# A change to a kernel

A Trainium2 kernel in raw Bass. Each change is traced through the code before it is run; then its result is given, and at the end why.

## The inputs

The reference program's inputs, by name, type and shape:

~~~text
x: float32 [4, 256, 256]
ctx_1024: float32 [4, 256, 128]
g_xattn: float32 [1]
g_ffn: float32 [1]
L0_xattn_in_proj_w: float32 [256, 128]
L0_xattn_conv_w: float32 [256, 4]
L0_xattn_conv_b: float32 [256]
L0_xattn_x_proj_w: float32 [40, 256]
L0_xattn_dt_proj_w: float32 [256, 8]
L0_xattn_dt_proj_b: float32 [256]
L0_xattn_A_log: float32 [256, 16]
L0_xattn_D: float32 [256]
L0_ffn_w_gate: float32 [1024, 256]
L0_ffn_w_up: float32 [1024, 256]
L0_ffn_w_down: float32 [256, 1024]
~~~

## The kernel

This version passes the check below. Parts that the changes do not touch are left out, as marked.

~~~python
import math
from contextlib import ExitStack
import concourse.bass as bass
from concourse import mybir
F32 = mybir.dt.float32
BF16 = mybir.dt.bfloat16
ALU = mybir.AluOpType
ACT = mybir.ActivationFunctionType
AX = mybir.AxisListType
P = 128
B, L, E = 4, 256, 256
DM, DS, DR, DC = 128, 16, 8, 4
I = 1024
HALF = E // P
LC = L // P
NI = I // P
NB = 2
# ... lines 18 to 24 left out
QB = 128.0
MAGIC = 1.5 * 2.0 ** 23
FOLDS = NI.bit_length() - 1
DVE_COLS = 88
DT0 = 96
class Chain:
    def __init__(self, sem, per_batch):
        self.sem, self.per_batch = sem, per_batch
# ... lines 33 to 35 left out
    def __call__(self, ins):
        self.count += 1
        ins.then_inc(self.sem, 1)
        self.eng.wait_ge(self.sem, self.base + self.count)
    def end(self):
        assert self.count == self.per_batch, (self.count, self.per_batch)
def gated_ssm_ffn(nc, x, ctx_1024, g_xattn, g_ffn, in_proj_w, conv_w, conv_b, x_proj_w, dt_proj_w, dt_proj_b,
                  A_log, D, w_gate, w_up, w_down, ident, hadamard, out):
    stack = ExitStack()
    with stack:
        def sb(name, shape, dt=F32):
            return stack.enter_context(nc.sbuf_tensor(name, shape, dt))
        def sem(name):
            return stack.enter_context(nc.semaphore(name))
# ... lines 50 to 75 left out
        zero_c = sb("zero_c", [P, 1])
# ... lines 77 to 119 left out
        qT = sb("qT", [P, HALF, L], BF16)
        wnat = sb("wnat", [P, 3, 2 * I])
        wq = sb("wq", [P, 3, 2 * I], BF16)
        wT = sb("wT", [P, 3, 2 * I], BF16)
        hT = sb("hT", [P, LC, NI, P])
        wsum = sb("wsum", [P, 3])
# ... lines 126 to 128 left out
        inter = wnat[:, 0].rearrange("p (t n) -> p t n", t=LC)
        had2 = wnat[:, 2, 0:4 * P].rearrange("p (j i c) -> p j i c", j=2, i=2)
        fold = wnat[:, 1].rearrange("p (t n) -> p t n", t=LC)
        sg = wq[:, 0:2].rearrange("p m n -> p (m n)").bitcast(F32).rearrange("p (t n) -> p t n", t=LC)
# ... lines 133 to 136 left out
        q2 = wq[:, 2].rearrange("p (t n) -> p t n", t=LC)
        q2T = sb("q2T", [P, LC, NI, P], BF16)
# ... lines 139 to 143 left out
        X = stack.enter_context(nc.psum_tensor("X", [P, 512], F32))[:]
# ... lines 145 to 147 left out
        wgT = wT[:, 0].rearrange("p (h i) -> p h i", h=HALF)
        wuT = wT[:, 1].rearrange("p (h i) -> p h i", h=HALF)
        wdT = wT[:, 2].rearrange("p (a o) -> p a o", a=NI)
        ld_consts, ld_ctx0, ld_inw, ld_taps, ld_small, ld_ctx, ld_x, ld_had, ld_gate = (
            sem(n) for n in ("ld_consts", "ld_ctx0", "ld_inw", "ld_taps", "ld_small", "ld_ctx", "ld_x", "ld_had",
                             "ld_gate"))
        ld_conv, ld_w = sem("ld_conv"), [sem(f"ld_w{i}") for i in range(3)]
        zeroed, consts, decay_zeroed = sem("zeroed"), sem("consts"), sem("decay_zeroed")
        pe_setup, act_setup, dve_setup = sem("pe_setup"), sem("act_setup"), sem("dve_setup")
        act_gate, dve_aneg, dve_consts = sem("act_gate"), sem("dve_aneg"), sem("dve_consts")
        dve_stat1, act_r1, dve_r1 = sem("dve_stat1"), sem("act_r1"), sem("dve_r1")
        wabs_done, pe_wsum, dve_winv, pool_wt, dve_wq, pe_wT, dve_wT = (
            sem(n) for n in ("wabs_done", "pe_wsum", "dve_winv", "pool_wt", "dve_wq", "pe_wT", "dve_wT"))
        act_tap, dve_conv, dve_drive = sem("act_tap"), sem("dve_conv"), sem("dve_drive")
        had_built, dve_fold, pool_fold_last = sem("had_built"), sem("dve_fold"), sem("pool_fold_last")
        pe_B, act_B, act_decay, pool_drive, dve_scan, pe_C, dve_prod, pe_acc = (
            sem(n) for n in ("pe_B", "act_B", "act_decay", "pool_drive", "dve_scan", "pe_C", "dve_prod", "pe_acc"))
        pe_xin, dve_inwk, act_conv, act_u, pe_xdbl, dve_split, act_dtlo, pe_draw = (
            sem(n) for n in ("pe_xin", "dve_inwk", "act_conv", "act_u", "pe_xdbl", "dve_split", "act_dtlo", "pe_draw"))
        act_spread, act_sp, delta_ready, du_ready, pool_zn, act_sz, pe_szT, act_szT, pe_y, dve_x2 = (
            sem(n) for n in ("act_spread", "act_sp", "delta_ready", "du_ready", "pool_zn", "act_sz", "pe_szT", "act_szT",
                             "pe_y", "dve_x2"))
# ... lines 170 to 179 stand in the diff
        dve_front_link = Chain(sem("dve_front_link"), 3)
        dve_once = sem("dve_once")
        act_r2_link = Chain(sem("act_r2_link"), 1)
        act_sp_link = Chain(sem("act_sp_link"), 1)
        pool_stage = sem("pool_stage")
        dve_split_link = Chain(sem("dve_split_link"), 1)
        dve_gs, dve_dq = sem("dve_gs"), sem("dve_dq")
        dve_ln_link = Chain(sem("dve_ln_link"), 6)
        dve_sc_link = Chain(sem("dve_sc_link"), 2)
        block = stack.enter_context(nc.Block())
        def front_bank(n):
            return bank4 if n < 2 else X
        def dt_bank(n):
            return bank5 if n == 0 else front_bank(n)
        def transform_bank(f, t):
            return BC if (f, t) in ((B - 2, 1), (B - 1, 0)) else UP
        def q2_bank(f, t):
            return (bank4 if t == 0 else X) if f < B - 2 else (X if (f, t) == (B - 1, 1) else PY[:])
        def down_bank(f, t):
            return bank5 if f < B - 2 and t == 0 else q2_bank(f, t)
        def drives_before(m):
            return m - DVE_DRIVES
# ... lines 202 to 219 left out
        def fold_last(t, eng, ops, cols, done):
            eng.wait_ge(dve_mul, LC * (B - 1) + t + 1)
            for i in range(FOLDS):
                src, dst = ((inter, fold), (fold, inter))[i % 2]
                src, dst = (v[:, t].rearrange("p (g s w c) -> p g s w c", s=2, w=NI >> (i + 1), c=P)[:, :, :, :, cols]
# ... lines 225 to 230 left out
        def _(sp):
# ... lines 232 to 241 left out
            sp.dma_start(wnat[:, 0].rearrange("p (a h) -> p a h", a=NI),
                         w_gate.rearrange("(a p) h -> p a h", p=P)).then_inc(ld_w[0], 16)
            sp.dma_start(xs[:].rearrange("p b c d -> p (b c) d"), tiles(x)).then_inc(ld_x, 16)
            sp.dma_start(wnat[:, 1].rearrange("p (a h) -> p a h", a=NI),
                         w_up.rearrange("(a p) h -> p a h", p=P)).then_inc(ld_w[1], 16)
            sp.dma_start(wnat[:, 2].rearrange("p (o i) -> p o i", o=HALF),
                         w_down.rearrange("(o p) i -> p o i", p=P)).then_inc(ld_w[2], 16)
            sp.dma_start(had[:], hadamard).then_inc(ld_had, 16)
            for b in range(B):
                for t in range(LC):
                    sp.wait_ge(dve_out, LC * b + t + 1)
# ... lines 253 to 256 left out
        def _(pe):
# ... lines 258 to 327 left out
                    for n in range(NB):
                        for c in range(LC):
                            last = nc.tensor.matmul(PY[:, E * c + P * h:E * c + P * (h + 1)],
                                                    prod[:, g % RING, h, n, P * c:P * (c + 1)], id32[:],
                                                    is_transpose=True, start=(j == 0 and h == n == c == 0), stop=False,
                                                    skip_group_check=True)
                last.then_inc(pe_acc, 1)
                if j == STEPS - 1:
                    pe.wait_ge(pool_diag, 1)
                    for h in range(HALF):
                        for c in range(LC):
                            last = nc.tensor.matmul(PY[:, E * c + P * h:E * c + P * (h + 1)],
                                                    u[:, b % 3, h, P * c:P * (c + 1)], diag[:, h],
                                                    start=False, stop=(h == HALF - 1 and c == LC - 1),
                                                    skip_group_check=True)
                    last.then_inc(pe_y, 1)
            def in_proj(n, halves=range(HALF)):
                if n == 1:
                    pe.wait_ge(act_setup, 4)
                    pe.wait_ge(dve_split, n)
                    pe.wait_ge(act_high0, n)
                    pe.wait_ge(act_dtlo, n)
# ... lines 350 to 356 stand in the diff
                                                inwT[:, DC - 1 - d, P * h:P * (h + 1)], ctxT[:, n, 0:L - d],
                                                start=(d == 0), stop=(d == DC - 1))
                if h == HALF - 1:
                    last.then_inc(pe_xin, 1)
            def x_dbl(n):
                pe.wait_ge(act_u, n + 1)
                if n == 0:
                    pe.wait_ge(act_setup, 1)
                if n >= 2:
                    pe.wait_ge(act_conv, n - 1)
                if n >= 4:
                    pe.wait_ge(dve_out, LC * (n - 3))
                for h in range(HALF):
                    last = nc.tensor.matmul(front_bank(n)[0:DT0 + DR, 0:L], xpwT[:, h, :], u[:, n % 3, h, :],
                                            start=(h == 0), stop=(h == HALF - 1))
                last.then_inc(pe_xdbl, 1)
            def dt_proj(n):
                pe.wait_ge(act_dtlo, n + 1)
                if n == 0:
                    pe.wait_ge(act_setup, 2)
                else:
                    pe.wait_ge(dve_split, n + 1)
# ... lines 379 to 381 left out
                                            dtlo[DT0:DT0 + DR, :], start=True, stop=True)
                last.then_inc(pe_draw, 1)
            def gate_T(k):
                pe.wait_ge(act_sz, k + 1)
                if k >= 1 and k + 1 < B:
                    pe.wait_ge(act_spread, k + 2)
                if k + 1 == B:
                    pe.wait_ge(dve_out, LC * (k - 2))
                for h in range(HALF):
                    for c in range(LC):
                        last = nc.tensor.transpose((bank5 if k == 0 else X)[:, E * c + P * h:E * c + P * (h + 1)],
                                                   sz[:, h, P * c:P * (c + 1)], id32[:])
                last.then_inc(pe_szT, 1)
            def tokens_T(f):
                pe.wait_ge(dve_q, f + 1)
                if f + 1 < B:
                    pe.wait_ge(act_szT, f + 2)
                else:
                    pe.wait_ge(dve_out, LC * (f - 1))
                for c in range(LC):
                    for h in range(HALF):
                        last = nc.tensor.transpose(X.bitcast(BF16)[:, L * h + P * c:L * h + P * (c + 1)],
# ... lines 404 to 410 stand in the diff
                    pe.wait_ge(act_szT, 1)
                elif t == 0 and f < B - 1:
                    pe.wait_ge(dve_out, LC * (f - 1) + 1)
                elif t == 0:
                    pe.wait_ge(act_tp, LC * f)
                elif 0 < f < B - 1:
                    pe.wait_ge(act_tq, LC * f)
                elif f == B - 1:
                    pe.wait_ge(act_tq, LC * f - 1)
                tokens_by(f, t, wgT, pe_gate)
            def up(f, t):
                pe.wait_ge(act_sg, LC * f + t + 1)
                tokens_by(f, t, wuT, pe_up)
            def tokens_by(f, t, w, done):
                for i in range(2):
                    for h in range(HALF):
                        last = nc.tensor.matmul((GP, UP)[t][:, 512 * i:512 * (i + 1)], qT[:, h, P * t:P * (t + 1)],
                                                w[:, h, 512 * i:512 * (i + 1)],
                                                start=(h == 0), stop=(h == HALF - 1))
                last.then_inc(done, 1)
            def inter_T(f, t):
                if f < B - 1:
                    pe.wait_ge(pool_fold, LC * f + t + 1)
# ... lines 434 to 436 left out
                if t == 1:
                    pe.wait_ge(act_tp, LC * f + 1)
                src = inter if f < B - 1 else fold
                for a in range(NI):
                    last = nc.tensor.transpose(GP[:, P * a:P * (a + 1)], src[:, t, P * a:P * (a + 1)], id32[:])
                last.then_inc(pe_tp, 1)
            def hadamard_mm(f, t):
                pe.wait_ge(act_tp, LC * f + t + 1)
# ... lines 445 to 448 left out
                    pe.wait_ge(dve_prod, B * STEPS)
                elif (f, t) == (B - 1, 0):
                    pe.wait_ge(act_tq, LC * f)
                elif f == B - 1:
                    pe.wait_ge(dve_mul, LC * f + 2)
                elif t == 0:
                    pe.wait_ge(dve_mul, LC * f + 2)
                else:
                    pe.wait_ge(act_tq, LC * f + 1)
                dst = transform_bank(f, t)
                for a in range(NI):
                    if f < B - 1:
                        last = nc.tensor.matmul(dst[:, E * (a // 2):E * (a // 2 + 1)], hT[:, t, a, :],
                                                had2[:, a % 2].rearrange("p i c -> p (i c)"),
                                                start=(a % 2 == 0), stop=(a % 2 == 1))
                    else:
                        last = nc.tensor.matmul(dst[:, P * a:P * (a + 1)], hT[:, t, a, :], had2[:, 0, 0],
                                                start=True, stop=True)
                last.then_inc(pe_h, 1)
            def q2_T(f, t):
                pe.wait_ge(dve_q2, LC * f + t + 1)
# ... lines 470 to 476 stand in the diff
                    pe.wait_ge(dve_x2, B)
# ... lines 478 to 490 stand in the diff
                last.then_inc(pe_dn, 1)
            def weight_sum():
                pe.wait_ge(wabs_done, 3)
                pe.wait_ge(act_setup, 3)
                nc.tensor.matmul(bank7[:, 0:3], onesf[:], wsum[:], start=True, stop=True).then_inc(pe_wsum, 1)
            def weight_T(i):
                m, part = divmod(i, 2)
                pe.wait_ge(dve_wq, m + 1)
                if i == 0:
                    pe.wait_ge(dve_winv, 1)
                if i >= 2:
                    pe.wait_ge(dve_wT, i - 1)
                bk = (bank7 if i % 2 == 0 else bank6).bitcast(BF16)
                for k in range(8):
                    if m < 2:
                        blk = wq[:, m].rearrange("p (a h c) -> p h a c", a=NI, h=HALF)[:, part, k, :]
                    else:
                        a, oh = 4 * part + k // 2, k % 2
                        blk = wq[:, m].rearrange("p (o a c) -> p o a c", o=HALF, a=NI)[:, oh, a, :]
                    last = nc.tensor.transpose(bk[:, P * k:P * (k + 1)], blk, id16[:])
                last.then_inc(pe_wT, 1)
# ... lines 512 to 526 left out
            for k in range(B):
                p, f, n = k - 2, k - 1, k + 2
                old, new, front = p >= 0, f >= 0, n < B
                for s in range(STEPS):
                    g = STEPS * k + s
                    if s == 2:
                        if old:
# ... lines 534 to 536 left out
                    if s == 3:
                        if new:
                            tokens_T(f)
                    if s == 5:
                        if new:
                            gate(f, 1)
                    if s == 6:
                        if k == 0:
                            weight_T(4)
                        if old:
# ... lines 547 to 558 left out
                    if s == 2:
                        if old:
                            q2_T(p, 0)
                            hadamard_mm(p, 1)
                    if s == 4:
                        if new:
                            gate(f, 0)
                    if s == 5:
                        if new:
# ... lines 568 to 570 left out
                    if s == 6:
                        if new:
# ... lines 573 to 576 left out
                    if s == 0:
                        if old:
                            hadamard_mm(p, 0)
                    if s == 2:
                        if old:
# ... lines 582 to 589 left out
                    if s == 4:
                        if k == 0:
                            weight_T(1)
                        if old:
# ... lines 594 to 599 left out
                    if s == 7:
                        if front:
                            dt_proj(n)
                        if new:
# ... lines 604 to 626 left out
        def _(act):
# ... lines 628 to 633 left out
            def copy_B(m):
# ... lines 635 to 639 left out
                nc.scalar.copy(Bs[:, m % RING], PB.rearrange("p (n l) -> p n l", n=NB)).then_inc(act_B, 1)
            def decays(m):
# ... lines 642 to 645 left out
                for h in range(HALF):
                    for n in range(NB):
                        last = nc.scalar.activation(decay[:, m % RING, h, n, 1:L], delta[:, b % 2, h, 1:L], ACT.Exp,
                                                    bias=zero_c[:], scale=aneg[:, h, NB * j + n:NB * j + n + 1])
                last.then_inc(act_decay, 1)
            def conv_out(n):
                act.wait_ge(pe_xin, n + 1)
                act.wait_ge(act_u, n)
                for h in range(HALF):
                    last = nc.scalar.activation(conv[:, h, :], X[:, L * h:L * (h + 1)], ACT.Identity, bias=cb[:, h:h + 1])
                last.then_inc(act_conv, 1)
            def silu_u(n):
                if n == 1:
                    act.wait_ge(pe_xin, n + 1)
                    for h in range(HALF):
                        last = nc.scalar.activation(u[:, n, h], bank4[:, L * h:L * (h + 1)], ACT.Silu, bias=cb[:, h:h + 1])
                    last.then_inc(act_u, 1)
                else:
# ... lines 664 to 667 left out
                    nc.scalar.activation(u[:, n % 3], conv[:], ACT.Silu, bias=zero_c[:]).then_inc(act_u, 1)
            def silu_z(n):
# ... lines 670 to 672 left out
                nc.scalar.activation(sz[:], zn[:], ACT.Silu, bias=zero_c[:]).then_inc(act_sz, 1)
            def high_pieces(n):
# ... lines 675 to 677 left out
                nc.scalar.copy(high[:], front_bank(n)[0:2 * 2 * DS, 0:L]).then_inc(act_high, 1)
                nc.scalar.copy(bc3[4 * DS:6 * DS, n], front_bank(n)[4 * DS:6 * DS, 0:L]).then_inc(act_high0, 1)
            def dt_rows(n):
                act.wait_ge(pe_xdbl, n + 1)
                nc.scalar.copy(dtlo[DT0:DT0 + DR, :], front_bank(n)[DT0:DT0 + DR, 0:L]).then_inc(act_dtlo, 1)
            def softplus(n):
# ... lines 684 to 687 left out
                for h in range(HALF):
                    v = dt_bank(n)[:, L * h:L * (h + 1)]
                    nc.scalar.activation(spr[:, h], v, ACT.Relu, bias=dtb[:, h:h + 1])
                    last = nc.scalar.activation(spa[:, h], v, ACT.Abs, bias=dtb[:, h:h + 1])
                last.then_inc(act_spread, 1)
                act.wait_ge(act_spread, n + 1)
                link(nc.scalar.activation(spe[:], spa[:], ACT.Exp, bias=zero_c[:], scale=-1.0))
                nc.scalar.activation(spl[:], spe[:], ACT.Ln, bias=one_c[:]).then_inc(act_sp, 1)
                link.end()
            def gate_out(k):
# ... lines 698 to 700 left out
                nc.scalar.activation(szT[:], (bank5 if k == 0 else X).rearrange("p (c e) -> p c e", c=LC), ACT.Copy,
                                     scale=tg[:, 0:1]).then_inc(act_szT, 1)
            def rstd2(f):
                link = act_r2_link.begin(act, f)
                act.wait_ge(dve_stat2, f + 1)
                link(nc.scalar.activation(ln2[:], mv2[:, :, 1], ACT.Ln, bias=eps_c[:]))
                nc.scalar.activation(r2[:], ln2[:], ACT.Exp, bias=zero_c[:], scale=-0.5).then_inc(act_r2, 1)
                link.end()
            def second_norm(f):
                act.wait_ge(dve_r2, f + 1)
                for c in range(LC):
                    last = nc.scalar.activation(xn[:, c], x2[:, f % 2, c], ACT.Identity, bias=mr2[:, c:c + 1],
                                                scale=rn2[:, c:c + 1])
                last.then_inc(act_xn, 1)
            def scale_tokens(f):
                act.wait_ge(dve_ainv, f + 1)
                for c in range(LC):
                    last = nc.scalar.activation(xn[:, c], xn[:, c], ACT.Identity, bias=magic_c[:], scale=ainv[:, c:c + 1])
                last.then_inc(act_xr, 1)
            def silu_gate(f, t):
                act.wait_ge(pe_gate, LC * f + t + 1)
                act.wait_ge(dve_gs, f + 1)
                nc.scalar.activation(sg[:, t], (GP, UP)[t][:], ACT.Silu, bias=zero_c[:], scale=gs[:, t:t + 1]).then_inc(act_sg, 1)
            def inter_out(f, t):
                act.wait_ge(pe_tp, LC * f + t + 1)
                nc.scalar.copy(hT[:, t].rearrange("p a c -> p (a c)"), GP[:]).then_inc(act_tp, 1)
            def quant_down(f, t):
                act.wait_ge(dve_sc, LC * f + t + 1)
                if LC * f + t >= 1:
# ... lines 730 to 735 stand in the diff
                nc.scalar.preload_act_table_set("natural_log_exp_and_others")
            setup_loads()
            for_silu()
            act.wait_ge(consts, 1)
            act.wait_ge(ld_taps, 16)
            act.wait_ge(ld_conv, 16 * 3)
            act.wait_ge(pe_xin, 1)
            for h in range(HALF):
                last = nc.scalar.activation(conv[:, h], bank4[:, L * h:L * (h + 1)], ACT.Identity, bias=cb[:, h:h + 1],
                                            scale=cw[:, h, DC - 1:DC])
            last.then_inc(act_tap, 1)
            act.wait_ge(pe_setup, 3)
            xp = PY[:, 0:HALF * P].rearrange("p (h k) -> p h k", h=HALF)
            nc.scalar.copy(xpwT[:, :, 0:DT0].rearrange("p h (i k) -> p h i k", i=3),
                           xp[:, :, DR:DR + 2 * DS].unsqueeze(2).to_broadcast([P, HALF, 3, 2 * DS]))
            nc.scalar.copy(xpwT[:, :, DT0:DT0 + DR], xp[:, :, 0:DR]).then_inc(act_setup, 1)
            act.wait_ge(pe_setup, 4)
            nc.scalar.copy(dtwT[DT0:DT0 + DR, :], PB[DT0:DT0 + DR, 0:E]).then_inc(act_setup, 1)
            act.wait_ge(ld_gate, 16 * 3)
            nc.scalar.activation(tg[:], gates[:], ACT.Tanh, bias=zero_c[:]).then_inc(act_gate, 1)
            act.wait_ge(dve_conv, 2 * (DC - 1))
            nc.scalar.activation(u[:, 0], conv[:], ACT.Silu, bias=zero_c[:]).then_inc(act_u, 1)
            for_exp()
            nc.scalar.activation(aneg[:], alog[:], ACT.Exp, bias=zero_c[:]).then_inc(act_gate, 1)
            dt_rows(0)
            high_pieces(0)
            act.wait_ge(pe_setup, 5)
            nc.scalar.copy(inwT[:].rearrange("p k e -> p (k e)"), UP[:]).then_inc(act_setup, 1)
            softplus(0)
            copy_B(0)
            act.wait_ge(pe_setup, 6)
            nc.scalar.copy(ctxT[:, 1:3], PC.rearrange("p (b l) -> p b l", b=2))
            nc.scalar.copy(ctxT[:, 3], PY[:, 0:L]).then_inc(act_setup, 1)
            act.wait_ge(dve_stat1, 1)
            nc.scalar.activation(ln1[:], mv1[:, :, 1], ACT.Ln, bias=eps_c[:]).then_inc(act_r1, 1)
            act.wait_ge(act_r1, 1)
            nc.scalar.activation(r1[:], ln1[:], ACT.Exp, bias=zero_c[:], scale=-0.5).then_inc(act_r1, 1)
            act.wait_ge(dve_aneg, 1)
            act.wait_ge(decay_zeroed, 1)
            decays(0)
# ... lines 776 to 781 stand in the diff
                for s in range(STEPS):
                    g = STEPS * k + s
                    if s == 0:
                        if new:
                            rstd2(f)
                    if s == 1:
                        if k == 0:
                            high_pieces(1)
                        if new:
                            second_norm(f)
                    if s == 2:
                        if k == 0:
                            dt_rows(1)
# ... lines 795 to 803 stand in the diff
                    if g + AHEAD < B * STEPS:
                        copy_B(g + AHEAD)
                        decays(g + AHEAD)
                    if s == 0:
                        if k == 0:
                            for_silu()
                            silu_u(1)
                            silu_z(0)
                            for_exp()
                    if s == 1:
                        if old:
                            quant_down(p, 0)
                            inter_out(p, 1)
                        if k >= 1:
                            gate_out(k)
                    if s == 3:
                        if k == 0:
                            softplus(1)
                        if front:
                            conv_out(n)
                    if s == 4:
                        if new or k + 1 < B:
                            for_silu()
                        if new:
                            silu_gate(f, 0)
                            silu_gate(f, 1)
                        if front:
                            silu_u(n)
                        if k + 1 < B:
                            silu_z(k + 1)
                        for_exp()
                    if s == 5:
                        if front:
                            dt_rows(n)
                    if s == 7:
                        if new:
                            inter_out(f, 0)
                        if front:
                            softplus(n)
            p, f = B - 2, B - 1
            rstd2(f)
            for_silu()
            second_norm(f)
# ... lines 847 to 859 stand in the diff
                b, j = divmod(m, STEPS)
                pool.wait_ge(act_B, m + 1)
                pool.wait_ge(du_ready, b + 1)
                if m >= RING:
                    pool.wait_ge(dve_scan, m - RING + 1)
                for h in range(HALF):
                    last = nc.gpsimd.tensor_tensor(
                        drive[:, m % RING, h], du[:, b % 2, h, :].unsqueeze(1).to_broadcast([P, NB, L]),
                        Bs[:, m % RING], ALU.mult)
                last.then_inc(pool_drive, 1)
            def norm_z(n):
                pool.wait_ge(dve_r1, 1)
                if n >= 1:
                    pool.wait_ge(act_sz, n)
                for h in range(HALF):
                    i = HALF * n + h
                    last = nc.gpsimd.tensor_scalar(zn[:, h], xs[:, n, h], r1[:, i:i + 1], mr1[:, i:i + 1],
                                                   ALU.mult, ALU.add)
                last.then_inc(pool_zn, 1)
            def fold_tile(f, t, stage):
                if stage == 0:
                    pool.wait_ge(dve_mul, LC * f + t + 1)
                    src, dst, done, gap = inter, fold, pool_stage, 4
                else:
                    pool.wait_ge(pool_stage, LC * f + t + 1)
                    src, dst, done, gap = fold, inter, pool_fold, 2
# ... lines 886 to 888 left out
            def weight_scale(m):
                pool.wait_ge(dve_winv, 1)
                pool.wait_ge(ld_w[m], 16)
                nc.gpsimd.tensor_scalar(wnat[:, m], wnat[:, m], winv[:, m:m + 1], MAGIC, ALU.mult, ALU.add
# ... lines 893 to 900 left out
            nc.gpsimd.memset(zero_c[:], 0.0)
# ... lines 902 to 915 left out
            for k in range(B):
                p, f, n = k - 2, k - 1, k + 2
                old, new, front = p >= 0, f >= 0, n < B
                for s in range(STEPS):
# ... lines 920 to 929 left out
                    if s == 6:
                        if new:
# ... lines 932 to 945 left out
                    if s == 4:
                        if new:
# ... lines 948 to 950 left out
                    if s == 5:
                        if new:
# ... lines 953 to 955 left out
                    if s == 7:
                        if new:
# ... lines 958 to 962 left out
        def _(dve):
# ... lines 964 to 1035 left out
            def stats2(f, link):
# ... lines 1037 to 1042 left out
                ins.then_inc(dve_stat2, 1)
            def second_rstd(f, link):
                dve.wait_ge(dve_stat2, f + 1)
                dve.wait_ge(act_r2, f + 1)
# ... lines 1047 to 1051 left out
                    ins = nc.vector.tensor_scalar(nt2[:, c], ve2[:, c], r2[:, c], -0.5, ALU.mult, ALU.mult)
                link(ins)
                for c in cols:
                    ins = nc.vector.tensor_scalar(rn2[:, c], nt2[:, c], 1.5, r2[:, c], ALU.add, ALU.mult)
                link(ins)
                for c in range(LC):
                    ins = nc.vector.tensor_scalar(mr2[:, cols[c]], mv2[:, c, 0:1], rn2[:, cols[c]], -1.0, ALU.mult, ALU.mult)
                ins.then_inc(dve_r2, 1)
            def token_scale(f, link):
                dve.wait_ge(act_xn, f + 1)
                link(nc.vector.tensor_reduce(amax[:], xn[:], AX.X, ALU.max, apply_absolute_value=True))
                cols = [slice(c, c + 1) for c in range(LC)]
                for c in cols:
                    ins = nc.vector.tensor_scalar(amax[:, c], amax[:, c], Q_EPS, 1.0 / QB, ALU.max, ALU.mult)
                link(ins)
                nc.vector.reciprocal(ainv[:], amax[:]).then_inc(dve_ainv, 1)
                for c in cols:
                    nc.vector.tensor_scalar(gs[:, c], amax[:, c], wmean[:, 0:1], None, ALU.mult)
                for c in cols:
                    ins = nc.vector.tensor_scalar(us[:, c], amax[:, c], wmean[:, 1:2], None, ALU.mult)
                ins.then_inc(dve_gs, 1)
                link.end()
# ... lines 1074 to 1083 stand in the diff
                dve.wait_ge(dve_gs, f + 1)
                nc.vector.scalar_tensor_tensor(out=inter[:, t], in0=(GP, UP)[t][:], scalar=us[:, t:t + 1], in1=sg[:, t],
                                               op0=ALU.mult, op1=ALU.mult).then_inc(dve_mul, 1)
            def absmax2(f, t):
                link = dve_sc_link.begin(dve, LC * f + t)
                dve.wait_ge(pe_h, LC * f + t + 1)
                a = am2[:, t:t + 1]
                link(nc.vector.tensor_reduce(a, transform_bank(f, t)[:], AX.X, ALU.max, apply_absolute_value=True))
                link(nc.vector.tensor_scalar(a, a, Q_EPS, 1.0 / QB, ALU.max, ALU.mult))
                nc.vector.reciprocal(sc2[:, t:t + 1], a).then_inc(dve_sc, 1)
                nc.vector.tensor_scalar(dq2[:, t:t + 1], a, wdn[:], None, ALU.mult).then_inc(dve_dq, 1)
                link.end()
# ... lines 1096 to 1105 stand in the diff
                if f >= 1:
                    dve.wait_ge(stored[t], 16 * f)
                nc.vector.scalar_tensor_tensor(out=ot[:, t], in0=down_bank(f, t)[:, 0:E], scalar=dq2[:, t:t + 1],
                                               in1=x2[:, f % 2, t], op0=ALU.mult, op1=ALU.add).then_inc(dve_out, 1)
            def weight_abs(m):
                dve.wait_ge(ld_w[m], 16)
                nc.vector.tensor_reduce(wsum[:, m:m + 1], wnat[:, m], AX.X, ALU.add,
                                        apply_absolute_value=True).then_inc(wabs_done, 1)
            def weight_means():
                dve.wait_ge(pe_wsum, 1)
                dve.wait_ge(act_gate, 1)
                link_once(nc.vector.tensor_scalar(wmean[:], bank7[:, 0:3], 1.0 / (2 * P * I), Q_EPS, ALU.mult, ALU.max))
                nc.vector.tensor_tensor(wdn[:], wmean[:, 2:3], tg[:, 1:2], ALU.mult)
                nc.vector.reciprocal(winv[:], wmean[:]).then_inc(dve_winv, 1)
            def weight_round(m):
                dve.wait_ge(pool_wt, m + 1)
                nc.vector.tensor_scalar(wq[:, m], wnat[:, m], MAGIC + 1.0, MAGIC, ALU.min, ALU.subtract).then_inc(dve_wq, 1)
            def weight_out(i):
                dve.wait_ge(pe_wT, i + 1)
                nc.vector.tensor_scalar(wT[:].rearrange("p m n -> p (m n)")[:, I * i:I * (i + 1)],
                                        (bank7 if i % 2 == 0 else bank6).bitcast(BF16), -1.0, None, ALU.max
                                        ).then_inc(dve_wT, 1)
# ... lines 1128 to 1145 left out
            dve.wait_ge(pe_setup, 1)
            nc.vector.tensor_copy(ctxT[:, 0], bank4[:, 0:L]).then_inc(dve_setup, 1)
            dve.wait_ge(pe_setup, 2)
            nc.vector.tensor_copy(inw0T, bank5[:, 0:E]).then_inc(dve_setup, 1)
            dve.wait_ge(ld_inw, 16)
            dve.wait_ge(ld_taps, 16)
            for k in range(DC):
                for h in range(HALF):
                    last = nc.vector.tensor_scalar(inwk[:, k, h], inw[:, h], cw[:, h, k:k + 1], None, ALU.mult)
                if k % 2 == 1:
                    last.then_inc(dve_inwk, 1)
            first_conv()
            weight_abs(0)
            split(0)
            dve.wait_ge(act_gate, 2)
            nc.vector.tensor_scalar(aneg[:], aneg[:], -1.0, None, ALU.mult).then_inc(dve_aneg, 1)
            first_norm()
            delta_on_vector(0)
            first_drive(0)
            scan(0)
            first_drive(1)
            dve.wait_ge(act_r1, 2)
# ... lines 1168 to 1174 stand in the diff
                for s in range(STEPS):
                    g = STEPS * k + s
                    if s == 1:
                        if new:
                            stats2(f, dve_ln_link.begin(dve, f))
                    if s == 3:
                        if k == 0:
                            split(1)
# ... lines 1183 to 1191 stand in the diff
                        if 1 <= k < B - 1:
                            split(k + 1)
                    if s == 1:
                        if new:
                            second_rstd(f, dve_ln_link)
                    if s == 2:
                        if old:
                            round_down(p, 0)
                        if new:
                            token_scale(f, dve_ln_link)
                    if s == 3:
                        if k == 0:
                            weight_means()
# ... lines 1205 to 1211 stand in the diff
                            result(p, 0)
                    if s == 5:
                        if k == 0:
                            weight_out(0)
                            delta_on_vector(1)
                            weight_round(1)
                    if s == 6:
                        if new:
                            gate_times_up(f, 0)
                    if s == 7:
                        if k == 0:
                            weight_out(3)
                        if old:
                            result(p, 1)
                        if new:
                            gate_times_up(f, 1)
                        if k == 0:
                            weight_out(5)
                    times_C(g)
# ... lines 1231 to 1244 stand in the diff
                    if s == 5:
                        if k == 0:
                            weight_out(1)
                    if s == 6:
                        if k == 0:
                            weight_round(2)
                            weight_out(2)
                    if s == 7:
                        if k == 0:
                            weight_out(4)
            p, f = B - 2, B - 1
            residual(f)
            stats2(f, dve_ln_link.begin(dve, f))
            second_rstd(f, dve_ln_link)
            token_scale(f, dve_ln_link)
# ... lines 1260 to 1282 stand in the diff
    return t.rearrange("b l n -> (b l) n").rearrange("(c p) n -> p c n", p=P)
_INS = ['x', 'ctx_1024', 'g_xattn', 'g_ffn', 'L0_xattn_in_proj_w', 'L0_xattn_conv_w', 'L0_xattn_conv_b',
        'L0_xattn_x_proj_w', 'L0_xattn_dt_proj_w', 'L0_xattn_dt_proj_b', 'L0_xattn_A_log', 'L0_xattn_D',
        'L0_ffn_w_gate', 'L0_ffn_w_up', 'L0_ffn_w_down']
def _constants():
    import numpy as np
    h = np.ones((1, 1), np.float32)
    while h.shape[0] < P:
        h = np.block([[h, h], [h, -h]])
    return {"ident": np.eye(P, dtype=np.float32), "hadamard": (h / math.sqrt(I)).astype(np.float32)}
def kernel(**inputs):
    import numpy as np
    import concourse.bacc as bacc
    from concourse.bass_utils import run_bass_kernel_spmd
    nc = bacc.Bacc("TRN2", target_bir_lowering=False, num_devices=1)
    arrays, args = {}, []
    for name, a in [(n, np.ascontiguousarray(inputs[n])) for n in _INS] + list(_constants().items()):
        arrays[f"in_{name}_dram"] = a
        args.append(nc.dram_tensor(f"in_{name}_dram", a.shape, mybir.dt.from_np(a.dtype), kind="ExternalInput").ap())
    out = nc.dram_tensor("out_0_dram", (B, L, E), F32, kind="ExternalOutput").ap()
    gated_ssm_ffn(nc, *args, out)
    return run_bass_kernel_spmd(nc, [arrays], core_ids=[0]).results[0]["out_0_dram"]
~~~

## The check

Each version is built for the chip and then run in the instruction-level simulator with its race detector on. The run must end, and the outputs must be finite and agree with the reference within bounds. A version can fail by a data race, a semaphore race, a deadlock, NaN or inf, wrong values, a read of memory that it has not written, or a refusal by the build. The simulator fills memory that was never written with NaN and refuses most reads of bytes that still belong to an earlier tile.

## Change 1, to the kernel above

~~~diff
--- before.py
+++ after.py
@@ -170,10 +170,10 @@
         dve_yg = sem("dve_yg")
         act_high, act_high0, pool_diag = sem("act_high"), sem("act_high0"), sem("pool_diag")
         dve_r2, act_xn, dve_ainv, act_xr = (sem(n) for n in ("dve_r2", "act_xn", "dve_ainv", "act_xr"))
-        dve_stat2, act_r2, dve_q, pe_qT, dve_qT, pe_gate, pe_up, act_sg, dve_mul = (
-            sem(n) for n in ("dve_stat2", "act_r2", "dve_q", "pe_qT", "dve_qT", "pe_gate", "pe_up", "act_sg", "dve_mul"))
-        pool_fold, pe_tp, act_tp, pe_h, dve_sc, act_tq, dve_q2, pe_q2T, dve_q2T, pe_dn, dve_out = (
-            sem(n) for n in ("pool_fold", "pe_tp", "act_tp", "pe_h", "dve_sc", "act_tq", "dve_q2", "pe_q2T", "dve_q2T",
+        dve_stat2, act_r2, dve_q, pe_qT, act_qT, pe_gate, pe_up, act_sg, dve_mul = (
+            sem(n) for n in ("dve_stat2", "act_r2", "dve_q", "pe_qT", "act_qT", "pe_gate", "pe_up", "act_sg", "dve_mul"))
+        pool_fold, pe_tp, act_tp, pe_h, dve_sc, act_tq, dve_q2, pe_q2T, act_q2T, pe_dn, dve_out = (
+            sem(n) for n in ("pool_fold", "pe_tp", "act_tp", "pe_h", "dve_sc", "act_tq", "dve_q2", "pe_q2T", "act_q2T",
                              "pe_dn", "dve_out"))
         stored = [sem(f"stored_{t}") for t in range(LC)]
         pool_front_link = Chain(sem("pool_front_link"), 4)
@@ -350,7 +350,7 @@
                 elif n == 2:
                     pass
                 else:
-                    pe.wait_ge(dve_qT, n - 2)
+                    pe.wait_ge(act_qT, n - 2)
                 for h in halves:
                     for d in range(DC):
                         last = nc.tensor.matmul(front_bank(n)[:, L * h + d:L * (h + 1)],
@@ -404,7 +404,7 @@
                                                    q[:, c, P * h:P * (h + 1)], id16[:])
                 last.then_inc(pe_qT, 1)
             def gate(f, t):
-                pe.wait_ge(dve_qT, f + 1)
+                pe.wait_ge(act_qT, f + 1)
                 if f == 0 and t == 0:
                     pe.wait_ge(dve_wT, 6)
                     pe.wait_ge(act_spread, 2)
@@ -470,7 +470,7 @@
                 if f < B - 2 and t == 0:
                     pe.wait_ge(act_tp, LC * f + 2)
                 elif f < B - 2:
-                    pe.wait_ge(dve_qT, f + 2)
+                    pe.wait_ge(act_qT, f + 2)
                     if f + 4 < B:
                         pe.wait_ge(act_conv, f + 3)
                 elif (f, t) == (B - 2, 0):
@@ -478,13 +478,13 @@
                 elif (f, t) != (B - 1, 1):
                     pe.wait_ge(dve_out, LC * f + t)
                 else:
-                    pe.wait_ge(dve_qT, B)
+                    pe.wait_ge(act_qT, B)
                 for a in range(NI):
                     last = nc.tensor.transpose(q2_bank(f, t).bitcast(BF16)[:, P * a:P * (a + 1)],
                                                q2[:, t, P * a:P * (a + 1)], id16[:])
                 last.then_inc(pe_q2T, 1)
             def down(f, t):
-                pe.wait_ge(dve_q2T, LC * f + t + 1)
+                pe.wait_ge(act_q2T, LC * f + t + 1)
                 for a in range(NI):
                     last = nc.tensor.matmul(down_bank(f, t)[:, 0:E], q2T[:, t, a, :], wdT[:, a, :],
                                             start=(a == 0), stop=(a == NI - 1))
@@ -730,6 +730,18 @@
                     act.wait_ge(dve_q2, LC * f + t)
                 nc.scalar.activation(tq, transform_bank(f, t)[:], ACT.Identity, bias=magic_c[:], scale=sc2[:, t:t + 1]
                                      ).then_inc(act_tq, 1)
+            def tokens_out(f):
+                act.wait_ge(pe_qT, f + 1)
+                nc.scalar.copy(qT[:], X.bitcast(BF16)[:, 0:HALF * L].rearrange("p (h l) -> p h l", h=HALF)
+                               ).then_inc(act_qT, 1)
+            def q2_out(f, t):
+                act.wait_ge(pe_q2T, LC * f + t + 1)
+                nc.scalar.copy(q2T[:, t], q2_bank(f, t).bitcast(BF16).rearrange("p (a c) -> p a c", a=NI)
+                               ).then_inc(act_q2T, 1)
+            def weight_abs(m):
+                act.wait_ge(ld_w[m], 16)
+                nc.scalar.activation(wq[:, m], wnat[:, m], ACT.Abs, bias=zero_c[:], accum_out=wsum[:, m:m + 1]
+                                     ).then_inc(wabs_done, 1)
             def for_silu():
                 nc.scalar.preload_act_table_set("silu_and_others")
             def for_exp():
@@ -776,6 +788,7 @@
             for m in range(1, AHEAD):
                 copy_B(m)
                 decays(m)
+            weight_abs(1)
             for k in range(B):
                 p, f, n = k - 2, k - 1, k + 2
                 old, new, front = p >= 0, f >= 0, n < B
@@ -795,9 +808,19 @@
                             gate_out(0)
                         if new:
                             scale_tokens(f)
+                    if s == 1:
+                        if k == 0:
+                            weight_abs(2)
                     if s == 3:
                         if old:
                             quant_down(p, 1)
+                            q2_out(p, 0)
+                    if s == 4:
+                        if new:
+                            tokens_out(f)
+                    if s == 6:
+                        if old:
+                            q2_out(p, 1)
                     if s == 7:
                         if front:
                             high_pieces(n)
@@ -847,13 +870,18 @@
             scale_tokens(f)
             inter_out(p, 1)
             quant_down(p, 0)
+            tokens_out(f)
             silu_gate(f, 0)
             quant_down(p, 1)
+            q2_out(p, 0)
             silu_gate(f, 1)
             inter_out(f, 0)
+            q2_out(p, 1)
             inter_out(f, 1)
             quant_down(f, 0)
+            q2_out(f, 0)
             quant_down(f, 1)
+            q2_out(f, 1)
         @block.gpsimd
         def _(pool):
             def drives(m):
@@ -1074,10 +1102,6 @@
             def round_tokens(f):
                 dve.wait_ge(act_xr, f + 1)
                 nc.vector.tensor_scalar(q[:], xn[:], MAGIC + QB - 1, MAGIC, ALU.min, ALU.subtract).then_inc(dve_q, 1)
-            def tokens_out(f):
-                dve.wait_ge(pe_qT, f + 1)
-                nc.vector.tensor_scalar(qT[:], X.bitcast(BF16)[:, 0:HALF * L].rearrange("p (h l) -> p h l", h=HALF),
-                                        -QB, None, ALU.max).then_inc(dve_qT, 1)
             def gate_times_up(f, t):
                 dve.wait_ge(act_sg, LC * f + t + 1)
                 dve.wait_ge(pe_up, LC * f + t + 1)
@@ -1096,10 +1120,6 @@
             def round_down(f, t):
                 dve.wait_ge(act_tq, LC * f + t + 1)
                 nc.vector.tensor_scalar(q2[:, t], tq, MAGIC + QB - 1, MAGIC, ALU.min, ALU.subtract).then_inc(dve_q2, 1)
-            def q2_out(f, t):
-                dve.wait_ge(pe_q2T, LC * f + t + 1)
-                nc.vector.tensor_scalar(q2T[:, t], q2_bank(f, t).bitcast(BF16).rearrange("p (a c) -> p a c", a=NI),
-                                        -QB, None, ALU.max).then_inc(dve_q2T, 1)
             def result(f, t):
                 dve.wait_ge(pe_dn, LC * f + t + 1)
                 dve.wait_ge(dve_dq, LC * f + t + 1)
@@ -1168,7 +1188,6 @@
             link_once(newton(link_once, r1[:], ve1, nt1))
             nc.vector.scalar_tensor_tensor(out=mr1[:], in0=mean1, scalar=-1.0, in1=r1[:],
                                            op0=ALU.mult, op1=ALU.mult).then_inc(dve_r1, 1)
-            weight_abs(1)
             for k in range(B):
                 p, f, n = k - 2, k - 1, k + 2
                 old, new, front = p >= 0, f >= 0, n < B
@@ -1183,9 +1202,6 @@
                     if s == 4:
                         if old:
                             round_down(p, 1)
-                    if s == 6:
-                        if old:
-                            q2_out(p, 1)
                     if g + 1 < B * STEPS:
                         scan(g + 1)
                     if s == 0:
@@ -1205,7 +1221,6 @@
                         if new:
                             round_tokens(f)
                         if old:
-                            q2_out(p, 0)
                             absmax2(p, 1)
                     if s == 4:
                         if old:
@@ -1231,14 +1246,9 @@
                     if s == 0:
                         if new:
                             residual(f)
-                        if k == 0:
-                            weight_abs(2)
                     if s == 1:
                         if old:
                             absmax2(p, 0)
-                    if s == 3:
-                        if new:
-                            tokens_out(f)
                     if s == 4:
                         if k == 0:
                             weight_round(0)
@@ -1260,23 +1270,18 @@
             round_tokens(f)
             absmax2(p, 0)
             round_down(p, 0)
-            tokens_out(f)
             absmax2(p, 1)
-            q2_out(p, 0)
             gate_times_up(f, 0)
             fold_last(0, dve, nc.vector, slice(0, DVE_COLS), dve_fold)
             gate_times_up(f, 1)
             result(p, 0)
             round_down(p, 1)
             fold_last(1, dve, nc.vector, slice(0, DVE_COLS), dve_fold)
-            q2_out(p, 1)
             absmax2(f, 0)
             result(p, 1)
             round_down(f, 0)
             absmax2(f, 1)
-            q2_out(f, 0)
             round_down(f, 1)
-            q2_out(f, 1)
             result(f, 0)
             result(f, 1)
 def tiles(t):
~~~

### Trace

1. The hunks, in order.
- Semaphores `dve_qT`, `dve_q2T` become `act_qT`, `act_q2T`; the waits in `in_proj`, `gate`, `q2_T` (twice) and `down` keep their values.
- ScalarE gains `tokens_out` (X to `qT`), `q2_out` (`q2_bank` to `q2T`), both plain copies, and `weight_abs(m)`: reads `wnat[:, m]`, writes `wq[:, m]` and `wsum[:, m]`, increments `wabs_done`.
- ScalarE schedule: `weight_abs(1)` before the loop, `weight_abs(2)` at k=0, s=1; `q2_out(p, 0)` s=3, `tokens_out(f)` s=4, `q2_out(p, 1)` s=6; five tail calls.
- VectorE loses both functions, with their `ALU.max` against `-QB`, and the calls `weight_abs(1)`, `weight_abs(2)`.

2. Counts. `act_qT`: k=1,2,3 give f=0,1,2, the tail f=3, total 4; the highest wait is `act_qT, B` = 4. `act_q2T`: k=2,3 give (0,0),(0,1),(1,0),(1,1), the tail (2,0),(2,1),(3,0),(3,1); increment number `LC*f+t+1` matches `down`. `wabs_done` now has two producers, VectorE once and ScalarE twice; the one printed wait is `wait_ge(wabs_done, 3)`, the full total, which only all three increments meet.

3. The dummy output `wq[:, m]` of `weight_abs`. Does the later `weight_round(m)` write follow it? It waits `pool_wt`; `weight_scale` waits `dve_winv`, which follows `pe_wsum`, which follows `wabs_done` 3. The same chain puts the in-place GpSimd write of `wnat[:, m]` behind the ScalarE read. `sg` and `q2` alias `wq` but are first written after `dve_wT` 6 in `gate(0, 0)`. `ld_w[m]` 16 orders the read behind the load. SBUF fp32 in, bf16 out and an fp32 accumulator are forms ScalarE takes; the Trainium skill, "ScalarE: Activation LUTs", puts abs in every table set. `wq` has no earlier printed writer. Closed by `wait_ge(wabs_done, 3)`.

4. The dropped clamp. `xn*ainv` lies in ±128, since `amax` is divided by `QB` before the reciprocal; adding `MAGIC` rounds to an integer, and a product a few ulp below -128 rounds to -128. The `max(-QB)` altered nothing; integers up to 128 are exact in bf16. The same holds for `sc2` and `q2`.

5. Overwriting `qT`. `tokens_out(f)` must follow the matmuls `gate`/`up` of f-1. It waits `pe_qT, f+1`, an increment on the last transpose of `tokens_T(f)`. Those readers are issued at k=f, `tokens_T(f)` at k=f+1, and the Trainium skill, "PSUM — Partial Sum Buffer", states that matmuls start and complete in program order. `q2T[:, t]` against `down(f-1, t)` closes the same way through `pe_q2T`. Separately, `tokens_T(f)` is known to follow them through `dve_q`, where VectorE has already waited `pe_up`.

6. What VectorE's queue ordered implicitly. Before, `q2_out(p, 0)` stood on VectorE ahead of `result(p, 0)`, and `tokens_out(f)` among other VectorE readers of X. Each bank needs a new chain.
- bank4 read by `q2_out(f, 0)`, f=0,1; `down_bank` is bank5. `down` waits `act_q2T`, `result` waits `pe_dn`, so `dve_out` still implies the copy finished. The next writer `q2_T(1, 0)` waits `act_tp` 4 = `inter_out(1, 1)` at k=3, s=1, long after; also `dve_q2` 3 is behind `result(0, 0)` on VectorE.
- X at k=2: `tokens_T(1)` (s=3) waits `act_szT` 3; `tokens_out(1)` reads; `q2_T(0, 1)` waits `act_qT` 2; `q2_out(0, 1)` reads; `down(0, 1)` writes X after `act_q2T` 2; `result(0, 1)` gives `dve_out` 2. `gate_T(3)` waits `dve_out, LC*(k-2)` = 2. Ordered.
- X at k=1: `tokens_out(0)` at s=4 reads X as bf16. `front` holds with n=3. `in_proj(3)` waits `act_qT, n-2` = 1, then writes X; ScalarE's `conv_out(3)` waits `pe_xin` 4.

7. The position of `conv_out(3)` on ScalarE. At k=1: p=-1, f=0, n=3, `new` and `front` true. In the printed second half of the step body:
`if s == 3: ... if front: conv_out(n)`.
So `conv_out(3)` is issued at k=1, s=3, with `act.wait_ge(pe_xin, n + 1)` = 4. The new call is
`if s == 4: if new: tokens_out(f)`,
one step later on the same queue. On VectorE it stood at `s == 3` on a different queue.

8. Who gives `pe_xin` 4? `conv` for batch 0 waits `pe_xin` 1, `silu_u(1)` waits 2, `conv_out(2)` at k=0, s=3 waits 3, `conv_out(3)` waits 4. The printed increment is in `in_proj`: `if h == HALF - 1: last.then_inc(pe_xin, 1)`. Value n+1 therefore comes from `in_proj(n)`, so 4 comes from `in_proj(3)`. Its branch is `if n == 1 ... elif n == 2: pass, else: pe.wait_ge(act_qT, n - 2)`, giving `act_qT` ≥ 1 for n=3. The TensorE call site of `in_proj(3)` is left out; its position does not matter, since the wait sits inside the function ahead of the matmuls.

9. Who gives `act_qT` 1? Only `tokens_out(0)`, issued by ScalarE at k=1, s=4. At k=0 `new` is false, so no earlier call exists. ScalarE reaches it only after passing `wait_ge(pe_xin, 4)` at k=1, s=3: the queue is one stream and a wait holds what follows it. The cycle:
- ScalarE: `conv_out(3)` waits `pe_xin` ≥ 4, value 3.
- TensorE: `in_proj(3)` waits `act_qT` ≥ 1, value 0.
- `act_qT` rises only in `tokens_out(0)`, behind `conv_out(3)`.
No third engine increments either semaphore in the printed lines. Could `in_proj(3)` split by `halves` avoid it? Every call with n=3 takes the `else` branch and its wait. In the passing version the wait was met by VectorE at k=1, s=3 after `pe_qT` 1, which did not depend on `conv_out(3)`. The cycle holds on every schedule.

10. Anything earlier? `weight_abs(2)` at k=0, s=1 waits only on the load `ld_w[2]`, issued by the sync queue with no printed dependence on ScalarE. `weight_sum` then gets 3 before `weight_means` at k=0, s=3. If `weight_sum` stands on TensorE ahead of `pe_xdbl` 2 or a `pe_B` that ScalarE needs at k=0 before that call, it would stall there; the call site is left out, and that stall would be of the same kind. The build has no new tensors. The neighbours of `weight_abs(1)` are `decays` and `copy_B`, on other buffers.

11. Later places, briefly. At k=2,3 `front` is false, so `conv_out` is absent and `tokens_out` at s=4 precedes `silu_gate`, whose `pe_gate` needs `act_qT`. In the tail `tokens_out(3)` precedes `silu_gate(3, 0)`, and each `q2_out` follows the `quant_down` its `dve_q2` needs. These are never reached.

12. Weighing. Counts, clamp and the `wq`/`wsum`/`wnat` accesses of k=0 close. The one certain fault is the cycle of step 9 at k=1, s=3, met before the first new `tokens_out` or `q2_out` runs. A complaint about the two-producer `wabs_done` is possible but the wait takes the full total. The forecast is a deadlock between `conv_out(3)` and `in_proj(3)`.

Verdict before the run: it deadlocks (chance of passing: 3 in 100).

### Result

The version deadlocked.

~~~text
DeadlockException: Deadlock detected!
simulate(): machine quiescent with 37 timeline(s) still parked — deadlock:
  Core 0: ACT waits for PE, PE waits for ACT.
  Core 0: ACT is stuck at I-1583 (EventSemaphore, just before kernel.py:655): pe_xin (Sem146) is 3 and must be >= 4. PE I-514 (Matmult, kernel.py:356) would add 1, but comes 7 instructions after I-507, where PE is stuck.
  Core 0: PE is stuck at I-507 (Matmult, kernel.py:356): act_qT (Sem176) is 0 and must be >= 1. ACT I-1587 (TensorCopy, kernel.py:735) would add 1, but comes 3 instructions after I-1583, where ACT is stuck; 3 more instructions would add
~~~

## Trying a fix

Step 9 of the trace found this cycle. ACT's `pe_xin` 3, needing 4, is `conv_out(3)`; PE's `act_qT` 0, needing 1, is `in_proj(3)`; I-1587 is `tokens_out(0)`. The repair issues `tokens_out(f)` before `conv_out(n)`; the message is cut after "3 more instructions would add".

~~~diff
--- before.py
+++ after.py
@@ -816,7 +816,4 @@
                             quant_down(p, 1)
                             q2_out(p, 0)
-                    if s == 4:
-                        if new:
-                            tokens_out(f)
                     if s == 6:
                         if old:
@@ -843,4 +840,6 @@
                         if k == 0:
                             softplus(1)
+                        if new:
+                            tokens_out(f)
                         if front:
                             conv_out(n)
~~~

`tokens_out(0)` now waits only for `pe_qT` 1, whose inputs `act_szT` 2 and `act_xr` 1 come from earlier ScalarE calls, so `in_proj(3)` can proceed. The counts stay at four. For k=2 and 3 the copy still precedes `silu_gate`, and the decays of step 3 are already issued. The remaining risk is a tail cycle through `q2_out`, where TensorE's call order is left out, or a race that the deadlock hid. Chance of passing: 83 in 100.

The patched version passed the check.

The run confirms that the patched version ends with outputs within bounds; it was not run on a chip. The patch cures the fault and keeps every wait of the change. Only the order at k=1 changes: `tokens_out(0)` now stands before `conv_out(3)`. At k=2 and 3, where `conv_out` is absent, the end of s=3 and the start of s=4 are the same place in ScalarE's stream, so at k=2 the `pe_qT` wait stood before the copies and decays of s=4 in the failing version as well. Another place, untried, is `conv_out(n)` at s=4, after `tokens_out(f)` and before `silu_u(n)`.

## Why change 1 failed

The rule, as the message shows it: an instruction behind a parked wait in the same engine's stream does not run. Before the change `conv_out(3)` had the same wait and `in_proj(3)` waited for the same copy, as `dve_qT` 1, but `tokens_out` ran on VectorE, so `conv_out(3)` could not hold it.

A chip would hang too (not run): the cycle does not depend on timing, and the Trainium skill, "Debugging Trainium Hangs", lists unsatisfiable semaphore waits as a cause of hangs.

The trace in hindsight. Steps 7 to 9 decided it and hold. One claim of step 6 is unsupported: it names `q2_T(1, 0)` as the next writer of `bank4`, although the bank definitions are left out. `q2_T(f, 0)` waits for `inter_out(f, 1)` to finish reading `GP`, which suggests that `GP` covers `bank4`; the next writer would then be `gate(1, 0)` at k=2, s=4, which waits `dve_out` 1 and so still follows `q2_out(0, 0)`.

Steps resting on left-out lines: step 8 numbered the `pe_xin` increments without the TensorE call sites, and the message confirms the fourth; steps 5 and 6 placed the `up`, `down` and `gate_T` calls partly unseen; step 10 left the `weight_sum` position open.

The first run settles step 10: both engines reached k=1, so no earlier stall occurred. The patched version keeps the two-producer `wabs_done`, the dummy write to `wq` and the plain copies without the clamp, so the checker accepts steps 2 to 4 for these inputs; on a chip this is not run. Its pass also shows that the tail calls of step 11 close no cycle. The trace named no second fault.

To carry over. When an instruction moves to another engine's queue, list every wait that stands before it on the new queue and check, with real loop indices, whether the increment that meets that wait depends, directly or through other engines, on the moved instruction. Check also whether the moved instruction's own waits depend on anything that now stands behind it.
